# A change to a kernel

A Trainium2 kernel in Tile for eight cores. Each change is traced through the code before it is run; then its result is given, and at the end why.

## The inputs

From the reference program:

~~~python
kernel_name = 'mk_seq_preln_d1_jaxref_r8_f2696e'
_drawn_inputs = setup_float32
def setup_float32(seed: int=0):
    np.random.seed(seed)
    _w = jnp.asarray
    def _L0_attn_setup():
        import jax, jax.numpy as jnp
        import numpy as np
        NUM_HEADS = 16
        HIDDEN = 128
        HEAD = HIDDEN // NUM_HEADS
        key = jax.random.key(0)
        k1, k2 = jax.random.split(key)
        embeddings = jax.random.normal(k1, (4, 256, HIDDEN), dtype=jnp.float32)
        w_qkv = jax.random.normal(k2, (HIDDEN, 3 * HIDDEN), dtype=jnp.float32) * (1.0 / np.sqrt(HIDDEN))
        return {'embeddings': embeddings, 'w_qkv': w_qkv}
    _L0_attn_in = _L0_attn_setup()
    def _L0_ffn_setup():
        import jax, jax.numpy as jnp
        import numpy as np
        EPS = 1e-09
        key = jax.random.key(0)
        k1, k2, k3, k4 = jax.random.split(key, 4)
        B, T, H, D, E = (2, 256, 128, 128, 8)
        x = jax.random.normal(k1, (B, T, H), dtype=jnp.float32)
        gate_w = jax.random.normal(k2, (E, H), dtype=jnp.float32) * 0.02
        gate_up_proj = jax.random.normal(k3, (E, H, 2 * D), dtype=jnp.float32) * 0.02
        down_proj = jax.random.normal(k4, (E, D, H), dtype=jnp.float32) * 0.02
        return {'x': x, 'gate_w': gate_w, 'gate_up_proj': gate_up_proj, 'down_proj': down_proj}
    _L0_ffn_in = _L0_ffn_setup()
    _d = {'L0_attn_embeddings': _L0_attn_in['embeddings'], 'L0_attn_w_qkv': _L0_attn_in['w_qkv'], 'L0_ffn_gate_w': _L0_ffn_in['gate_w'], 'L0_ffn_gate_up_proj': _L0_ffn_in['gate_up_proj'], 'L0_ffn_down_proj': _L0_ffn_in['down_proj']}
    _x0 = _d['L0_attn_embeddings']
    _d['L0_attn_embeddings'] = jax.random.normal(jax.random.fold_in(jax.random.key(0), 1), (16, 512, 128), dtype=_x0.dtype)
    del _x0
    return _d
def setup_float32(seed=0):
    import zlib
    import numpy as np
    out = dict(_drawn_inputs(seed))
    spreads = {}
    factors = {'L0_ffn_gate_w': 8.0, 'L0_ffn_gate_up_proj': 8.0, 'L0_ffn_down_proj': 8.0}
    for name, (base, spread) in spreads.items():
        noise = np.random.default_rng([zlib.crc32(name.encode()), seed]).standard_normal(out[name].shape)
        drawn = base * np.exp(spread * noise) if base else spread * noise
        out[name] = jnp.asarray(drawn.astype(out[name].dtype))
    for name, factor in factors.items():
        out[name] = (out[name] * factor).astype(out[name].dtype)
    return out
def setup_inputs():
    return {k: jnp.asarray(v).astype(jnp.bfloat16) for k, v in setup_float32(0).items()}
~~~

## The kernel

This version passes the check below.

~~~python
import math
import concourse.bass as bass
from concourse import mybir
from concourse.masks import make_identity
F32 = mybir.dt.float32
BF16 = mybir.dt.bfloat16
ACT = mybir.ActivationFunctionType
ALU = mybir.AluOpType
AX = mybir.AxisListType
ENG = mybir.EngineType
NCORE = 8
H = 16
D = 8
HID = 128
NE = 8
SCALE = 1.0 / math.sqrt(128.0)
GROUPS = [list(range(8))]
BLOCKS = [(0, 0, 2), (0, 2, 2), (1, 0, 2), (1, 2, 2)]
def input_shard_spec():
    return {"L0_attn_embeddings": (("core_a", "core_b", "hbm"), None, None)}
def kernel(tc, ins, outs):
    nc = tc.nc
    x_d = ins["L0_attn_embeddings"]
    w_d = ins["L0_attn_w_qkv"]
    gw_d = ins["L0_ffn_gate_w"]
    gu_d = ins["L0_ffn_gate_up_proj"]
    dp_d = ins["L0_ffn_down_proj"]
    out_d = outs[0]
    PSUM = bass.MemoryType.PSUM
    DRAM = bass.MemoryType.DRAM
    with (
        tc.tile_pool(name="const", bufs=1) as cp,
        tc.tile_pool(name="work", bufs=2) as wp,
        tc.tile_pool(name="pt", bufs=5) as pp,
        tc.tile_pool(name="dr", bufs=2, space=DRAM) as drp,
        tc.tile_pool(name="ps_s", bufs=2, space=PSUM) as ps_s,
        tc.tile_pool(name="ps_f", bufs=1, space=PSUM) as ps_f,
        tc.tile_pool(name="ps_o", bufs=1, space=PSUM) as ps_o,
        tc.tile_pool(name="ps_m", bufs=1, space=PSUM) as ps_m,
    ):
        x_sb = cp.tile([128, 2, 4, HID], BF16, name="x_sb")
        xr = x_d.rearrange("b (p t) h -> p b t h", t=4)
        nc.sync.dma_start(out=x_sb[:, 0], in_=xr[:, 0])
        w_sb = cp.tile([128, 384], BF16, name="w_sb")
        nc.scalar.dma_start(out=w_sb[:], in_=w_d[:, :])
        nc.sync.dma_start(out=x_sb[:, 1], in_=xr[:, 1])
        gw_sb = cp.tile([NE, HID], BF16, name="gw_sb")
        nc.sync.dma_start(out=gw_sb[:], in_=gw_d[:, :])
        gu_sb = cp.tile([128, NE, 256], BF16, name="gu_sb")
        nc.sync.dma_start(out=gu_sb[:], in_=gu_d.rearrange("e h q -> h e q"))
        dp_sb = cp.tile([128, NE, HID], BF16, name="dp_sb")
        nc.sync.dma_start(out=dp_sb[:], in_=dp_d.rearrange("e q h -> q e h"))
        epsb = cp.tile([128, 1], F32, name="epsb")
        nc.vector.memset(epsb[:], 1e-5)
        idb = cp.tile([128, 128], BF16, name="idb")
        idf = cp.tile([128, 128], F32, name="idf")
        mask = cp.tile([128, H], F32, name="mask")
        nhalf = cp.tile([128, 8], F32, name="nhalf")
        vaug = cp.tile([128, 2, 4, H, 9], BF16, name="vaug")
        make_identity(nc, idb[:])
        nc.gpsimd.memset(mask[:], 1.0)
        nc.gpsimd.affine_select(
            out=mask[:], in_=mask[:], compare_op=ALU.is_ge, fill=0.0, base=0,
            pattern=[[-8, H]], channel_multiplier=1,
        )
        nc.gpsimd.affine_select(
            out=mask[:], in_=mask[:], compare_op=ALU.is_ge, fill=0.0, base=7,
            pattern=[[8, H]], channel_multiplier=-1,
        )
        nc.gpsimd.memset(nhalf[:], -0.5)
        nc.gpsimd.memset(vaug[:], 1.0)
        make_identity(nc, idf[:])
        kT = [cp.tile([128, 512], BF16, name=f"kT{b}") for b in range(2)]
        qT = [cp.tile([128, 512], BF16, name=f"qT{b}") for b in range(2)]
        qm = [[cp.tile([128, 512], BF16, name=f"qm{b}_{h}") for h in range(H)] for b in range(2)]
        xnT = [cp.tile([128, 512], BF16, name=f"xnT{b}") for b in range(2)]
        gwT = cp.tile([128, NE], F32, name="gwT")
        def ln_stats(src, nt):
            st = wp.tile([128, nt, 6], F32, name=f"st{nt}")
            mv = wp.tile([128, nt, 2], F32, name=f"mv{nt}")
            for t in range(nt):
                nc.vector.bn_stats(st[:, t, :], src[:, t, :])
            for t in range(nt):
                nc.vector.bn_aggr(mv[:, t, :], st[:, t, :])
            return mv
        def ln_rstd_pool(mv, nt):
            rs = wp.tile([128, nt], F32, name=f"rs{nt}")
            nc.gpsimd.tensor_scalar(rs[:], mv[:, :, 1], 1e-5, None, op0=ALU.add)
            nc.gpsimd.tensor_tensor(out=rs[:], in0=rs[:], in1=nhalf[:, :nt], op=ALU.pow)
            return rs
        def ln_rstd_act(mv, nt):
            rs = wp.tile([128, nt], F32, name=f"rs{nt}")
            nc.scalar.activation(rs[:], mv[:, :, 1], ACT.Sqrt, bias=epsb[:])
            nc.vector.reciprocal(rs[:], rs[:])
            return rs
        def ln_apply(xn, src, mv, rs, t):
            nc.vector.tensor_scalar(
                xn, src, mv[:, t, 0:1], rs[:, t : t + 1], op0=ALU.subtract, op1=ALU.mult
            )
        def stage_a(b):
            S = {}
            def stats():
                S["mv"] = ln_stats(x_sb[:, b], 4)
                S["rs"] = ln_rstd_act(S["mv"], 4) if b == 0 else ln_rstd_pool(S["mv"], 4)
                S["xn"] = wp.tile([128, 4, HID], BF16, name="xn")
            def trans():
                for t in range(4):
                    ln_apply(S["xn"][:, t, :], x_sb[:, b, t, :], S["mv"], S["rs"], t)
                tp = ps_m.tile([128, 512], BF16, name="tp", tag="m")
                for t in range(4):
                    nc.tensor.transpose(tp[:, t * 128 : (t + 1) * 128], S["xn"][:, t, :], idb[:])
                nc.vector.tensor_copy(xnT[b][:], tp[:])
            def qk():
                kp = ps_f.tile([128, 512], F32, name="kp", tag="f")
                nc.tensor.matmul(kp[:], w_sb[:, 128:256], xnT[b][:], start=True, stop=True)
                qp = ps_m.tile([128, 512], F32, name="qp", tag="m")
                nc.tensor.matmul(qp[:], w_sb[:, 0:128], xnT[b][:], start=True, stop=True)
                if b == 0:
                    nc.scalar.copy(kT[b][:], kp[:])
                else:
                    nc.vector.tensor_copy(kT[b][:], kp[:])
                nc.vector.tensor_copy(qT[b][:], qp[:])
            def v():
                vp = ps_f.tile([128, 4, H, D], F32, name="vp", tag="f")
                for t in range(4):
                    nc.tensor.matmul(
                        vp[:, t], xnT[b][:, t * 128 : (t + 1) * 128], w_sb[:, 256:384],
                        start=True, stop=True,
                    )
                nc.vector.tensor_copy(vaug[:, b, :, :, 0:8], vp[:])
            return stats, trans, qk, v
        def make_mask(b, h, eng):
            eng.tensor_scalar(
                qm[b][h][:], qT[b][:], mask[:, h : h + 1], 1.0, op0=ALU.mult, op1=ALU.mult
            )
        def attn_slot(blk, i, o_ps):
            b, t0, nt = BLOCKS[blk]
            q0, nq = t0 * 128, nt * 128
            nh = 2 // nt
            heads = [i * nh + j for j in range(nh)]
            s_ps = ps_s.tile([128, nh, 4, nq], F32, name=f"s_ps{nt}", tag="s")
            for j, h in enumerate(heads):
                for kc in range(4):
                    nc.tensor.matmul(
                        s_ps[:, j, kc], kT[b][:, kc * 128 : (kc + 1) * 128],
                        qm[b][h][:, q0 : q0 + nq], start=True, stop=True,
                    )
            p = pp.tile([128, nh, 4, nq], BF16, name=f"p{nt}", tag="p")
            nc.scalar.activation(p[:], s_ps[:], ACT.Exp, scale=SCALE)
            def pv():
                for j, h in enumerate(heads):
                    for qt in range(nt):
                        for kc in range(4):
                            nc.tensor.matmul(
                                o_ps[:, qt, h, :], p[:, j, kc, qt * 128 : (qt + 1) * 128],
                                vaug[:, b, kc, h, :],
                                start=(h == 0 and qt == 0 and kc == 0), stop=(kc == 3),
                                skip_group_check=True,
                            )
            return pv
        class Post:
            def __init__(self, blk, o_ps, last):
                self.b, self.t0, self.nt = BLOCKS[blk]
                self.o_ps, self.last = o_ps, last
                self.tok = self.nt * 128
                self.ne = 4 // self.nt
                self.gu, self.tbs = {}, {}
            def norm(self):
                nt, o_ps = self.nt, self.o_ps
                rec = wp.tile([128, nt, H], F32, name=f"rec{nt}")
                nc.vector.reciprocal(rec[:], o_ps[:, :, :, 8])
                ctx = wp.tile([128, nt, H, D], F32, name=f"ctx{nt}")
                nc.vector.tensor_tensor(
                    out=ctx[:], in0=o_ps[:, :, :, 0:8],
                    in1=rec[:].unsqueeze(3).to_broadcast([128, nt, H, D]), op=ALU.mult,
                )
                self.x1 = wp.tile([128, nt, HID], F32, name=f"x1{nt}", bufs=3)
                nc.vector.tensor_tensor(
                    out=self.x1[:], in0=ctx[:].rearrange("p t h d -> p t (h d)"),
                    in1=x_sb[:, self.b, self.t0 : self.t0 + nt, :], op=ALU.add,
                )
                self.mv = ln_stats(self.x1, nt)
                self.rs = ln_rstd_pool(self.mv, nt)
            def ln2(self):
                nt = self.nt
                h2 = wp.tile([128, nt, HID], F32, name=f"h2{nt}")
                for t in range(nt):
                    ln_apply(h2[:, t, :], self.x1[:, t, :], self.mv, self.rs, t)
                hp = ps_m.tile([128, nt * 128], F32, name=f"hp{nt}", tag="m")
                for t in range(nt):
                    nc.tensor.transpose(hp[:, t * 128 : (t + 1) * 128], h2[:, t, :], idf[:])
                self.h2T32 = wp.tile([128, nt * 128], F32, name=f"h2T32{nt}")
                nc.vector.tensor_copy(self.h2T32[:], hp[:])
                self.h2T = wp.tile([128, nt * 128], BF16, name=f"h2T{nt}")
                nc.vector.tensor_copy(self.h2T[:], self.h2T32[:])
            def logits(self):
                nt = self.nt
                bc = [128, nt, NE]
                lg = ps_m.tile([128, nt, NE], F32, name=f"lg{nt}", tag="m")
                for t in range(nt):
                    nc.tensor.matmul(
                        lg[:, t, :], self.h2T32[:, t * 128 : (t + 1) * 128], gwT[:],
                        start=True, stop=True,
                    )
                mx = wp.tile([128, nt], F32, name=f"mx{nt}")
                nc.vector.tensor_reduce(out=mx[:], in_=lg[:], op=ALU.max, axis=AX.X)
                self.sh = sh = wp.tile(bc, F32, name=f"sh{nt}")
                nc.vector.tensor_tensor(
                    out=sh[:], in0=lg[:], in1=mx[:].unsqueeze(2).to_broadcast(bc), op=ALU.subtract
                )
            def route(self):
                nt = self.nt
                bc = [128, nt, NE]
                pe = wp.tile(bc, F32, name=f"pe{nt}")
                nc.scalar.activation(pe[:], self.sh[:], ACT.Exp)
                sm = wp.tile([128, nt], F32, name=f"sm{nt}")
                nc.vector.tensor_reduce(out=sm[:], in_=pe[:], op=ALU.add, axis=AX.X)
                nc.vector.reciprocal(sm[:], sm[:])
                pn = wp.tile(bc, F32, name=f"pn{nt}")
                nc.vector.tensor_tensor(
                    out=pn[:], in0=pe[:], in1=sm[:].unsqueeze(2).to_broadcast(bc), op=ALU.mult
                )
                top = wp.tile([128, nt, 8], F32, name=f"top{nt}")
                for t in range(nt):
                    nc.vector.max(out=top[:, t, :], in_=pn[:, t, :])
                s2 = wp.tile([128, nt], F32, name=f"s2{nt}")
                nc.vector.scalar_tensor_tensor(
                    out=s2[:], in0=top[:, :, 0], scalar=1e-9, in1=top[:, :, 1],
                    op0=ALU.add, op1=ALU.add,
                )
                nc.vector.reciprocal(s2[:], s2[:])
                nc.vector.memset(top[:, :, 2:8], -1.0)
                rem = wp.tile(bc, F32, name=f"rem{nt}")
                for t in range(nt):
                    nc.vector.match_replace(
                        out=rem[:, t, :], in_to_replace=top[:, t, :],
                        in_values=pn[:, t, :], imm_value=0.0,
                    )
                sel = wp.tile(bc, F32, name=f"sel{nt}")
                nc.vector.tensor_tensor(out=sel[:], in0=pn[:], in1=rem[:], op=ALU.subtract)
                nc.vector.tensor_tensor(
                    out=sel[:], in0=sel[:], in1=s2[:].unsqueeze(2).to_broadcast(bc), op=ALU.mult
                )
                s3 = wp.tile([128, nt], F32, name=f"s3{nt}")
                nc.vector.tensor_reduce(out=s3[:], in_=sel[:], op=ALU.add, axis=AX.X)
                nc.vector.tensor_scalar(s3[:], s3[:], 1e-9, None, op0=ALU.add)
                nc.vector.reciprocal(s3[:], s3[:])
                self.r = wp.tile([128, NE, nt], BF16, name=f"r{nt}")
                nc.vector.scalar_tensor_tensor(
                    out=self.r[:].rearrange("p e t -> p t e"), in0=sel[:], scalar=0.5,
                    in1=s3[:].unsqueeze(2).to_broadcast(bc),
                    op0=ALU.mult, op1=ALU.mult,
                )
                self.c = wp.tile([128, NE, self.tok], BF16, name=f"c{nt}")
            def rbc_dma(self):
                nt = self.nt
                rt = ps_m.tile([NE * nt, 128], BF16, name=f"rt{nt}", tag="m")
                nc.tensor.transpose(rt[:], self.r[:].rearrange("p e t -> p (e t)"), idb[:])
                rts = wp.tile([NE * nt, 128], BF16, name=f"rts{nt}")
                nc.vector.tensor_copy(rts[:], rt[:])
                rd = drp.tile([NE * nt, 128], BF16, name=f"rd{nt}")
                nc.sync.dma_start(out=rd[:], in_=rts[:])
                self.rb = wp.tile([128, NE, self.tok], BF16, name=f"rb{nt}")
                nc.sync.dma_start(
                    out=self.rb[:].rearrange("p e q -> p (e q)"),
                    in_=rd[:].rearrange("a q -> (a q)").unsqueeze(0).to_broadcast([128, NE * self.tok]),
                )
            def rbc_pe(self):
                nt = self.nt
                self.rb = []
                for i in range(2 if nt == 1 else 4):
                    pool, tag = (ps_s, "s")
                    rb = pool.tile([128, self.ne, self.tok], F32, name=f"rbp{nt}", tag=tag)
                    for j in range(self.ne):
                        for t in range(nt):
                            e = i * self.ne + j
                            nc.tensor.matmul(
                                rb[:, j, t * 128 : (t + 1) * 128],
                                self.r[:, e, t : t + 1].to_broadcast([128, 128]), idb[:],
                                start=True, stop=True,
                            )
                    self.rb.append(rb)
            def gu_mm(self, i, w, tail=False):
                ne, tok = self.ne, self.tok
                if w == 0:
                    if tail:
                        gu = ps_s.tile([128, 2, ne, tok], F32, name=f"gut{self.nt}", tag="s")
                    else:
                        gu = ps_f.tile([128, 2, ne, tok], F32, name=f"gu{self.nt}", tag="f")
                    self.gu[i] = gu
                for j in range(ne):
                    nc.tensor.matmul(
                        self.gu[i][:, w, j], gu_sb[:, i * ne + j, w * 128 : (w + 1) * 128],
                        self.h2T[:], start=True, stop=True,
                    )
            def glu(self, i):
                ne, tok, gu = self.ne, self.tok, self.gu[i]
                th = wp.tile([128, ne, tok], BF16, name="th", tag="th")
                nc.scalar.activation(th[:], gu[:, 0], ACT.Tanh, scale=0.5)
                ta = wp.tile([128, ne, tok], BF16, name="ta", tag="ta")
                nc.vector.scalar_tensor_tensor(
                    out=ta[:], in0=th[:], scalar=1.0, in1=gu[:, 0], op0=ALU.add, op1=ALU.mult
                )
                tb = wp.tile([128, ne, tok], BF16, name="tb", tag="tb", bufs=6)
                nc.vector.tensor_tensor(out=tb[:], in0=ta[:], in1=gu[:, 1], op=ALU.mult)
                self.tbs[i] = tb
            def group(self, i, tail=False):
                self.gu_mm(i, 0, tail)
                self.gu_mm(i, 1, tail)
                self.glu(i)
            def scale(self, i, eng):
                sl = slice(i * self.ne, (i + 1) * self.ne)
                rb = self.rb[i][:] if isinstance(self.rb, list) else self.rb[:, sl, :]
                eng.tensor_tensor(out=self.c[:, sl, :], in0=self.tbs[i][:], in1=rb, op=ALU.mult)
            def down(self):
                for t in range(self.nt):
                    self.down_mm(t)
                self.emit()
            def down_mm(self, t):
                nt = self.nt
                if t == 0:
                    self.dn = ps_m.tile([128, nt, HID], F32, name=f"dn{nt}", tag="m")
                dn = self.dn
                if True:
                    for e in range(NE):
                        nc.tensor.matmul(
                            dn[:, t, :], self.c[:, e, t * 128 : (t + 1) * 128], dp_sb[:, e, :],
                            start=(e == 0), stop=(e == NE - 1),
                        )
            def emit(self):
                nt, dn = self.nt, self.dn
                ob = wp.tile([128, nt * HID], BF16, name=f"ob{nt}")
                nc.vector.tensor_tensor(
                    out=ob[:], in0=self.x1[:].rearrange("p t h -> p (t h)"),
                    in1=dn[:].rearrange("p t h -> p (t h)"), op=ALU.add,
                )
                every = wp.tile([128, NCORE, nt * HID], BF16, name=f"every{nt}")
                with tc.collective(replica_groups=GROUPS, shared_outs=[every[:]], sems=1) as cc:
                    (recv,) = cc.sems
                    inc = cc.remote_dma_broadcast_einops(
                        every[:], ob[:], remote_sem=recv, repeat="R p f -> S p R f"
                    )
                    cc.wait_inc(recv, inc, acquire=[every[:]])
                ov = out_d.rearrange("(r b) (p t) h -> b p r t h", b=2, t=4)
                nc.sync.dma_start(
                    out=ov[self.b, :, :, self.t0 : self.t0 + nt, :],
                    in_=every[:].rearrange("p r (t h) -> p r t h", h=HID),
                )
        a0 = stage_a(0)
        a1 = stage_a(1)
        slots = [(blk, i) for blk in range(len(BLOCKS)) for i in range(8 * BLOCKS[blk][2])]
        pending = []
        sched = {}
        def at(s, f):
            sched.setdefault(s, []).append(f)
        with tc.manual_schedule(engines={ENG.PE, ENG.Activation}):
            for f in a0[:3]:
                f()
            for h in range(3):
                make_mask(0, h, nc.vector)
            for s, (blk, i) in enumerate(slots):
                nt = BLOCKS[blk][2]
                if i == 0:
                    o_ps = ps_o.tile([128, nt, H, 9], F32, name=f"o_ps{nt}", tag="o")
                pv = attn_slot(blk, i, o_ps)
                if s == 0:
                    a0[3]()
                if s < 13:
                    make_mask(0, s + 3, nc.vector)
                if s == 2:
                    gwp = ps_m.tile([128, NE], BF16, name="gwp", tag="m")
                    nc.tensor.transpose(gwp[:], gw_sb[:], idb[0:NE, 0:NE])
                    nc.vector.tensor_copy(gwT[:], gwp[:])
                if s in (3, 5, 7, 9):
                    a1[(s - 3) // 2]()
                if 12 <= s < 28:
                    make_mask(1, s - 12, nc.gpsimd)
                if len(pending) == 2:
                    pending.pop(0)()
                pending.append(pv)
                for f in sched.pop(s, []):
                    f()
                if i == 8 * nt - 1 and blk < len(BLOCKS) - 1:
                    P = Post(blk, o_ps, False)
                    at(s + 2, P.norm)
                    at(s + 6, P.ln2)
                    at(s + 8, P.logits)
                    at(s + 10, P.route)
                    at(s + 14, P.rbc_dma)
                    for g in range(4 if nt == 2 else 2):
                        at(s + 9 + 3 * g, lambda P=P, g=g: P.gu_mm(g, 0))
                        at(s + 10 + 3 * g, lambda P=P, g=g: P.gu_mm(g, 1))
                        at(s + 11 + 3 * g, lambda P=P, g=g: P.glu(g))
                        at(s + 20 + g, lambda P=P, g=g: P.scale(g, nc.gpsimd))
                    for t in range(nt):
                        at(s + 25 + t, lambda P=P, t=t: P.down_mm(t))
                    at(s + 25 + nt, P.emit)
            for pv in pending:
                pv()
            for s in sorted(sched):
                for f in sched[s]:
                    f()
            P = Post(len(BLOCKS) - 1, o_ps, True)
            P.norm()
            P.ln2()
            P.logits()
            P.group(0, tail=True)
            P.group(1, tail=True)
            P.route()
            if P.nt == 2:
                P.group(2)
                P.group(3, tail=True)
            P.rbc_pe()
            for g in range(4 if P.nt == 2 else 2):
                P.scale(g, nc.vector)
            P.down()
~~~

## The check

Each version is built for the chip and then run in the instruction-level simulator with its race detector on. The run must end, and the outputs must be finite and agree with the reference within bounds. A version can fail by a data race, a semaphore race, a deadlock, NaN or inf, wrong values, a read of memory that it has not written, or a refusal by the build. The simulator fills memory that was never written with NaN and refuses most reads of bytes that still belong to an earlier tile. Tile gives a tile its slot at its first write; tiles of one tag take their slots in the order in which the code first writes them, while other ready work may be reordered; a deadlock over slots is found when the kernel is built.

## Change 1, to the kernel above

~~~diff
--- before.py
+++ after.py
@@ -34,7 +34,7 @@
         tc.tile_pool(name="pt", bufs=5) as pp,
         tc.tile_pool(name="dr", bufs=2, space=DRAM) as drp,
         tc.tile_pool(name="ps_s", bufs=2, space=PSUM) as ps_s,
-        tc.tile_pool(name="ps_f", bufs=1, space=PSUM) as ps_f,
+        tc.tile_pool(name="ps_f", bufs=2, space=PSUM) as ps_f,
         tc.tile_pool(name="ps_o", bufs=1, space=PSUM) as ps_o,
         tc.tile_pool(name="ps_m", bufs=1, space=PSUM) as ps_m,
     ):
@@ -163,7 +163,7 @@
                 self.b, self.t0, self.nt = BLOCKS[blk]
                 self.o_ps, self.last = o_ps, last
                 self.tok = self.nt * 128
-                self.ne = 4 // self.nt
+                self.ne = 2 // self.nt
                 self.gu, self.tbs = {}, {}
             def norm(self):
                 nt, o_ps = self.nt, self.o_ps
@@ -266,27 +266,24 @@
                     in_=rd[:].rearrange("a q -> (a q)").unsqueeze(0).to_broadcast([128, NE * self.tok]),
                 )
             def rbc_pe(self):
-                nt = self.nt
+                nt, n = self.nt, 2 * self.ne
                 self.rb = []
-                for i in range(2 if nt == 1 else 4):
-                    pool, tag = (ps_s, "s")
-                    rb = pool.tile([128, self.ne, self.tok], F32, name=f"rbp{nt}", tag=tag)
-                    for j in range(self.ne):
+                per = 4 // self.nt
+                for i in range(NE // per):
+                    rb = ps_s.tile([128, per, self.tok], F32, name=f"rbp{nt}", tag="s")
+                    for e in range(per):
                         for t in range(nt):
-                            e = i * self.ne + j
                             nc.tensor.matmul(
-                                rb[:, j, t * 128 : (t + 1) * 128],
-                                self.r[:, e, t : t + 1].to_broadcast([128, 128]), idb[:],
+                                rb[:, e, t * 128 : (t + 1) * 128],
+                                self.r[:, i * per + e, t : t + 1].to_broadcast([128, 128]), idb[:],
                                 start=True, stop=True,
                             )
-                    self.rb.append(rb)
-            def gu_mm(self, i, w, tail=False):
+                    self.rb += [rb[:, k * n : (k + 1) * n, :] for k in range(per // n)]
+            def gu_mm(self, i, w, gu=None):
                 ne, tok = self.ne, self.tok
                 if w == 0:
-                    if tail:
-                        gu = ps_s.tile([128, 2, ne, tok], F32, name=f"gut{self.nt}", tag="s")
-                    else:
-                        gu = ps_f.tile([128, 2, ne, tok], F32, name=f"gu{self.nt}", tag="f")
+                    if gu is None:
+                        gu = ps_f.tile([128, 2, ne, tok], F32, name=f"gu{self.nt}", tag="f")[:]
                     self.gu[i] = gu
                 for j in range(ne):
                     nc.tensor.matmul(
@@ -301,17 +298,23 @@
                 nc.vector.scalar_tensor_tensor(
                     out=ta[:], in0=th[:], scalar=1.0, in1=gu[:, 0], op0=ALU.add, op1=ALU.mult
                 )
-                tb = wp.tile([128, ne, tok], BF16, name="tb", tag="tb", bufs=6)
-                nc.vector.tensor_tensor(out=tb[:], in0=ta[:], in1=gu[:, 1], op=ALU.mult)
-                self.tbs[i] = tb
-            def group(self, i, tail=False):
-                self.gu_mm(i, 0, tail)
-                self.gu_mm(i, 1, tail)
+                if i % 2 == 0:
+                    self.tbs[i // 2] = wp.tile([128, 2, ne, tok], BF16, name="tb", tag="tb", bufs=6)
+                nc.vector.tensor_tensor(
+                    out=self.tbs[i // 2][:, i % 2], in0=ta[:], in1=gu[:, 1], op=ALU.mult
+                )
+            def group(self, i, gu=None):
+                self.gu_mm(i, 0, gu)
+                self.gu_mm(i, 1, gu)
                 self.glu(i)
             def scale(self, i, eng):
-                sl = slice(i * self.ne, (i + 1) * self.ne)
-                rb = self.rb[i][:] if isinstance(self.rb, list) else self.rb[:, sl, :]
-                eng.tensor_tensor(out=self.c[:, sl, :], in0=self.tbs[i][:], in1=rb, op=ALU.mult)
+                n = 2 * self.ne
+                sl = slice(i * n, (i + 1) * n)
+                rb = self.rb[i] if isinstance(self.rb, list) else self.rb[:, sl, :]
+                eng.tensor_tensor(
+                    out=self.c[:, sl, :], in0=self.tbs[i][:].rearrange("p a e q -> p (a e) q"),
+                    in1=rb, op=ALU.mult,
+                )
             def down(self):
                 for t in range(self.nt):
                     self.down_mm(t)
@@ -387,14 +390,17 @@
                     at(s + 8, P.logits)
                     at(s + 10, P.route)
                     at(s + 14, P.rbc_dma)
-                    for g in range(4 if nt == 2 else 2):
-                        at(s + 9 + 3 * g, lambda P=P, g=g: P.gu_mm(g, 0))
-                        at(s + 10 + 3 * g, lambda P=P, g=g: P.gu_mm(g, 1))
-                        at(s + 11 + 3 * g, lambda P=P, g=g: P.glu(g))
-                        at(s + 20 + g, lambda P=P, g=g: P.scale(g, nc.gpsimd))
+                    nu = 4 * nt
+                    for g in range(nu):
+                        k = s + 8 + (3 * g + 1) // 2
+                        at(k, lambda P=P, g=g: P.gu_mm(g, 0))
+                        at(k, lambda P=P, g=g: P.gu_mm(g, 1))
+                        at(k + 1, lambda P=P, g=g: P.glu(g))
+                    for g in range(nu // 2):
+                        at(max(s + 20, s + 8 + 3 * g + 4), lambda P=P, g=g: P.scale(g, nc.gpsimd))
                     for t in range(nt):
-                        at(s + 25 + t, lambda P=P, t=t: P.down_mm(t))
-                    at(s + 25 + nt, P.emit)
+                        at(s + 24 + t, lambda P=P, t=t: P.down_mm(t))
+                    at(s + 24 + nt, P.emit)
             for pv in pending:
                 pv()
             for s in sorted(sched):
@@ -404,13 +410,12 @@
             P.norm()
             P.ln2()
             P.logits()
-            P.group(0, tail=True)
-            P.group(1, tail=True)
+            for g in range(2 * P.nt):
+                P.group(g)
             P.route()
-            if P.nt == 2:
-                P.group(2)
-                P.group(3, tail=True)
+            for g in range(2 * P.nt, 4 * P.nt):
+                P.group(g)
             P.rbc_pe()
-            for g in range(4 if P.nt == 2 else 2):
+            for g in range(2 * P.nt):
                 P.scale(g, nc.vector)
             P.down()
~~~

### Trace

**Step 1. Hunks in order.**
- Pools: `ps_f` goes from `bufs=1` to `bufs=2` (PSUM, tag "f").
- `Post.__init__`: `self.ne = 2 // self.nt`. Every block has nt=2, so ne goes from 2 to 1.
- `rbc_pe`: tiles of `per` = 4//2 = 2 experts in tag "s"; `self.rb` becomes a list of APs.
- `gu_mm`: the `tail` flag and its tag "s" tile go; `gu` is a `ps_f` AP of [128, 2, 1, 256].
- `glu`, `group`: one `tb` tile [128, 2, 1, 256] per pair of units, `i % 2` choosing the half.
- `scale`: n = 2 experts per call, with a rearranged `tbs[i]`.
- Schedule: eight units at `s + 8 + (3 * g + 1) // 2`; scales at `max(s + 20, s + 12 + 3g)`; `down_mm` moves from s+25+t to s+24+t, and emit from s+27 to s+26.
- Tail: eight `group(g)` calls around `route`, then `rbc_pe`, four scales and `down`.

**Step 2. PSUM space.**
- Tag "s": 1·4·256·4 = 4096 bytes, 2 banks, times 2 = 4 banks.
- Tag "f": kp 2048, vp 4·128·4 = 2048, gu 2·1·256·4 = 2048; 1 bank times 2 = 2 banks. Before, gu was 4096 in one buffer, also 2 banks.
- Tag "o": 2·16·9·4 = 1152, 1 bank. Tag "m": at most 2048, 1 bank.
- The sum is 4+2+1+1 = 8 banks, exactly full.

**Step 3. gu in one bank.** Both halves of a unit now share a bank. Does the `start=True` of w=1 damage w=0? Each half is a single matmul with start and stop, and the Trainium skill's PSUM page says that the first-matmul flag clears status bits and not data. Half 0 is complete, so it survives. Could Tanh read half 0 while the PE writes half 1? Tile orders two engines on one bank of a tensor, and both matmuls precede `self.glu(i)` in the code. Nothing is lost here.

**Step 4. Unit indices and shapes.** Unit i runs 0..7. `gu_sb[:, i * ne + j, ...]` reads expert i, so unit 0 is expert 0, unit 4 is expert 4 and unit 7 is expert 7. `self.tbs[i // 2]` is created at i = 0, 2, 4, 6 and filled at `i % 2`. The output [128,1,256] matches `ta` and `gu[:, 1]`. The rearrange "p a e q -> p (a e) q" gives [128,2,256], with pair i holding experts 2i and 2i+1, equal to `sl`. The indices agree.

**Step 5. rbc_pe.** n = 2, per = 2, i = 0..3, each rb is [128,2,256] = 2048 bytes, and `per // n` = 1 AP is added. Four entries meet four scales. The third rb waits for a slot until `P.scale(0, nc.vector)` has read rb 0. That scale is on DVE and needs only rb 0, tbs[0] and c; no PE instruction behind rb 2 is needed. It closes. The GpSimd scales read `self.rb` as the SBUF tile of `rbc_dma`, so GpSimd touches no PSUM.

**Step 6. Unit timing.** k is s+8, 10, 11, 13, 14, 16, 17, 19, and glu follows at k+1: 9, 11, 12, 14, 15, 17, 18, 20. Scales fall at 20, 20, 20, 21. At s+20, glu 7 was inserted before the scales, and scale 3, which needs unit 7, is at s+21. `down_mm(0)` at s+24 follows all scales. At most two gu tiles are live against two slots: unit 1 is written at s+10 after glu 0 at s+9, and so on. The "f" tag is safe. Six `tb` buffers hold four tiles of one Post; the next Post's first tb is at s+16+9 = s+25, after the scales.

**Step 7. Tag "m" under the new down times.** Tag "m" has one slot: `ps_m` has `bufs=1`. Its users are tp, qp, gwp, hp, lg, rt and dn. `dn` is first written by `down_mm(0)`, also written by `down_mm(1)`, and last read in `emit`. Does another "m" tile get its first write between `down_mm(0)` and `emit`?

Posts are registered at slots 15, 31 and 47. For P0 (s=15): `down_mm(0)` at 39, `down_mm(1)` at 40, `emit` at 41. For P1 (s=31): norm 33, ln2 37, logits 39, route 41, rbc_dma 45, and units 0 and 1 at 39 and 41.

Slot 39 therefore holds both P0's `down_mm(0)` and P1's `logits`. `sched.setdefault(s, []).append(f)` keeps insertion order, and P0 registered at slot 15, before P1 at slot 31. The list at 39 is: P0.down_mm(0), P1.logits, P1.gu_mm(0,0), P1.gu_mm(0,1).

**Step 8. Follow the slot.** The first write in slot 39 is by P0's eight matmuls into `dn[:, 0, :]`, which take the only "m" slot. The next PE work in the code is `lg = ps_m.tile([128, nt, NE], F32, ..., tag="m")` and its matmul. It needs dn released. The release depends on all accessors of dn: `down_mm(0)`, `down_mm(1)`, and the DVE add in `emit`, `in1=dn[:].rearrange(...)`. `down_mm(1)` is traced in slot 40, after the lg matmuls.

Can the PE run `down_mm(1)` first? The loop stands under `tc.manual_schedule(engines={ENG.PE, ENG.Activation})`, which by its name keeps the PE in code order. Then the lg matmul waits for dn's release, dn's release waits for emit, emit waits for `down_mm(1)`, and that stands behind the lg matmul on the PE. The cycle is closed.

**Step 9. Same question for the version before.** There P0's `down_mm(0)` was at 40, `down_mm(1)` at 41, `emit` at 42. P1.logits at 39 came earlier, its lg being read by DVE in `logits` itself. P1.route at 41 allocates no PSUM, and rbc_dma's rt comes at 45. No "m" tile lay between dn's first write and emit. Moving by one slot is what brings logits inside. P1 against P2 repeats it: 31+24 = 55 and 47+8 = 55.

**Step 10. Remaining places.** P2's leftovers are run in sorted order: down_mm at 71 and 72, emit at 73, with no newer Post registered. The tail's `down` calls both `down_mm` and `emit` together. No hazard there.

**Step 11. Weighing.** The one fault found is the single "m" slot: lg asks for it in slot 39 while dn is half written and its other half is queued behind lg on the PE. Space, indices and bank sharing close. The only doubt is whether the manual schedule could let `down_mm(1)` pass the lg matmuls; its stated engine set includes the PE. The forecast is a deadlock over slots, found when the kernel is built.

Verdict before the run: it deadlocks (chance of passing: 6 in 100).

### Result

The version deadlocked.

~~~text
concourse.bass_interp.DeadlockException: Deadlock detected!
Tile lg2_1056 (needed by I-1057, InstMatmult from kernel.py::201) is waiting for a slot of tag 'm' of pool 'ps_m' (bufs=1); all of that tag's slots are held by dn2_1047.
If the tiles on a line above must be live at the same time, raise bufs= for their tag or give some of them another tag.
Core 0, ins I-1058, InstMatmult from kernel.py::201 deadlocked waiting for instruction I-1057, InstMatmult from kernel.py::201 to start in instruction I-1058
Core 0, ins I-1060, InstTensorReduce from kernel.py::206 deadlocked waiting for instruction I-1058, InstMatmult from kernel.py::201 to complete in instruction I-1060
Core 0, ins I-1060, InstTensorReduce from kernel.py::206 deadlocked waiting for instruction I-1057, InstMatmult from kernel.py::201 to complete in instruction I-1060
Core 0, ins I-1062, InstTensorTensor from kernel.py::208 deadlocked waiting for instruction I-1058, InstMatmult from kernel.py::201 to complete in instruction I-1062
Core 0, ins I-1062, InstTensorTensor from kernel.py::208 deadlocked waiting for instruction I-1060, InstTensorReduce from kernel.py::206 to complete in instruction I-1062
Core 0, ins I-1062, InstTensorTensor from kernel.py::208 deadlocked waiting for instruction I-1057, InstMatmult from kernel.py::201 to complete in instruction I-1062
Core 0, ins I-1064, InstMatmult from kernel.py::289 deadlocked waiting for instruction I-1058, InstMatmult from kernel.py::201 to start in instruction I-1064
Core 0, ins I-1065, InstMatmult from kernel.py::289 deadlocked waiting for instruction I-1064, InstMatmult from kernel.py::289 to start in instruction I-1065
Core 0, ins I-1067, InstMatmult from kernel.py::144 deadlocked waiting for instruction I-1065, InstMatmult from kernel.py::289 to start in instruction I-1067
Core 0, ins I-1068, InstMatmult from kernel.py::144 deadlocked waiting for instruct
~~~

## Trying a fix

Steps 7 and 8 found this: lg2_1056, wanted by I-1057, waits for tag 'm' (bufs=1), held by dn2_1047. The two `s + 24` lines set it off. The eight banks are full, so the repair must move `dn`'s first write past `logits`; this also mends slot 55.

~~~diff
--- before.py
+++ after.py
@@ -400,6 +400,6 @@
                         at(max(s + 20, s + 8 + 3 * g + 4), lambda P=P, g=g: P.scale(g, nc.gpsimd))
                     for t in range(nt):
-                        at(s + 24 + t, lambda P=P, t=t: P.down_mm(t))
-                    at(s + 24 + nt, P.emit)
+                        at(s + 25 + t, lambda P=P, t=t: P.down_mm(t))
+                    at(s + 25 + nt, P.emit)
             for pv in pending:
                 pv()
~~~

The first Post's down work falls in slots 40 and 41 with emit in 42, after the next `logits` at 39 and before `rbc_dma` at 45. The second Post repeats this at 56 to 58, between 55 and 61. The half-size units, two "f" slots and paired `tb` tiles stay. PSUM remains at eight banks. What remains is a second fault hidden by the deadlock, in the tail's `ps_f` units or `rbc_pe`; steps 5 and 6 leave little room for one. Chance of passing: 91 in 100.

The patched version passed the check.

The run confirms that the slot cycle is gone and that no second fault stopped the check; the patched version was not run on a chip. The patch cures the fault and gives up only the one-slot advance of `down_mm` and `emit`. The cause's "the repair must move `dn`'s first write past `logits`" is false: full banks rule out another "m" slot, but `logits` could move ahead of `dn`, which no run tested.

## Why change 1 failed

The deciding rule comes from how Tile hands out slots: a new tile of a full tag waits until every access of the tile that holds the slot is done, and a manual schedule issues the PE's work in code order. Before the change `s + 25` protected these lines: `dn` was first written one slot after the next Post's `logits` and read by `emit` before `rbc_dma` wrote `rt`.

On a chip. The build stops while the instructions are being ordered, so no program exists and nothing reaches a chip.

The trace in hindsight. The forecast was right, by the right cause. Steps 7 and 8 decided it and hold in substance.

One false wording, in step 8: "The first write in slot 39 is by P0's eight matmuls". `attn_slot` writes `s_ps`, and a pending `pv` writes `o_ps`, earlier in that slot. The eight matmuls are the first there of tag "m", which leaves the finding intact.

Step 8 took PE code order from `manual_schedule` "by its name", a guess. The "to start" waits between matmuls in the message bear it out, and with it settle the doubt kept in step 11. The run of the patched version showed no second fault, which fits the closing of space, indices and bank sharing in steps 2 to 5.

To carry over. When a scheduled call moves by even one slot under a fixed PE order, list, for each tag, every first write of another tile between a split tile's first write and its last access, across neighbouring blocks and in insertion order within a slot. The order deadlocks where such a write finds no free slot of its tag and, for every slot of that tag, an access that the slot's release needs stands behind that write, directly or through what it waits for.
